# A change to a kernel

A Trainium2 kernel in raw Bass. Each change is traced through the code before it is run; then its result is given, and at the end why.

## The inputs

The reference program's inputs, by name, type and shape:

~~~text
x: float32 [6250, 256]
src: int32 [200000]
dst: int32 [200000]
edge_type_8: int32 [200000]
edge_weight1: float32 [200000, 1]
L0_gnn_weight: float32 [8, 256, 256]
L0_gnn_bias: float32 [256]
L1_gnn_Wq: float32 [256, 256]
L1_gnn_Wk: float32 [256, 256]
L1_gnn_Wv: float32 [256, 256]
L1_gnn_Wp: float32 [256, 256]
L1_gnn_bp: float32 [256]
L1_gnn_ln1_g: float32 [256]
L1_gnn_ln1_b: float32 [256]
L1_gnn_ln2_g: float32 [256]
L1_gnn_ln2_b: float32 [256]
L1_gnn_W1: float32 [256, 1024]
L1_gnn_b1: float32 [1024]
L1_gnn_W2: float32 [1024, 256]
L1_gnn_b2: float32 [256]
~~~

## The kernel

This version passes the check below. Parts that the changes do not touch are left out, as marked.

~~~python
from contextlib import ExitStack
import numpy as np
import concourse.bass as bass
from concourse import mybir
F32 = mybir.dt.float32
BF16 = mybir.dt.bfloat16
I32 = mybir.dt.int32
I16 = mybir.dt.int16
ALU = mybir.AluOpType
ACT = mybir.ActivationFunctionType
AX = mybir.AxisListType
P = 128
N, D, E = 6250, 256, 200000
REL, HEADS = 8, 8
HD = D // HEADS
# ... lines 16 to 35 left out
QUAD = 4
PAIR_T = T // 2
PAIRS = PAIR_T + W - 1
WALK = 2 * PAIRS
QUADS = WALK // QUAD
WALK_G = WALK // P
assert T % 2 == 0 and WALK % QUAD == 0 and WALK % P == 0
AW = D + HEADS
CH = P // HEADS
CHUNKS = WALK // CH
CHQ = CH // QUAD
ROW_RING = 3 * CHQ
ROW = 2 * D + HEADS
LAG_B = 2 * CHQ
# ... lines 50 to 56 left out
SCALE = 1.0 / float(np.sqrt(HD))
class Count:
    def __init__(self, sem):
        self.sem = sem
    def done(self, e, i):
        e.wait_ge(self.sem, i + 1)
    def free(self, e, i, ring):
        if i >= ring:
            e.wait_ge(self.sem, i - ring + 1)
class Chain:
    def __init__(self, e, sem):
        self.e, self.sem, self.n = e, sem, 0
    def __call__(self, ins):
        self.upto(self.add(ins))
    def add(self, ins):
        ins.then_inc(self.sem, 1)
        self.n += 1
        return self.n
# ... lines 75 to 77 left out
def staggered(chain, items, *steps):
    items = list(items)
    done = [[] for _ in steps]
    for n in range(len(items) + len(steps) - 1):
        for k, step in enumerate(steps):
            if 0 <= n - k < len(items):
                if k:
                    chain.upto(done[k - 1][n - k])
                ins = step(items[n - k])
                done[k].append(chain.add(ins) if ins is not None else 0)
    chain.upto(chain.n)
def build(nc, a, out):
    ctx = ExitStack()
    with ctx:
        def sb(name, cols, dt=F32, rows=P):
            return ctx.enter_context(nc.sbuf_tensor(name, [rows, cols], dt))
        def sem(name):
            return ctx.enter_context(nc.semaphore(name))
# ... lines 96 to 105 left out
        node_a = sb("node_a", (W + 1) * AW)
        EDGE_S = 12928
        big = sb("big", W * D + EDGE_S)
        node_b, edge_s = big[:, 0:W * D], big[:, W * D:]
        walk_s = sb("walk_s", 4 * WALK)
# ... lines 111 to 114 left out
        table = sb("table", (BLOCKS - 1) * BT + CC, I32)
        iota_q = sb("iota_q", 512)
        iota_p, neg_p, one_p = sb("iota_p", 1), sb("neg_p", 1), sb("one_p", 1)
        ident = sb("ident", P)
        early = sb("early", P + 512 + 256 + 480)
        ident_b = sb("ident_b", P, BF16)
        STATS = 3
        stats = sb("stats", STATS * 6)
        mv = sb("mv", W * 2)
        mv2 = sb("mv2", 2 * W * 2)
        rstd, nmr = sb("rstd", W), sb("nmr", W)
        pb = ctx.enter_context(nc.psum_tensor("pb", [P, 8, 512], F32))
        class Cut:
            def __init__(self, region):
                self.region, self.at = region, 0
            def __call__(self, cols, dt=F32):
                words = cols if dt in (F32, I32) else -(-cols // 2)
                piece = self.region[:, self.at:self.at + words]
                self.at += words
                assert self.at <= self.region.shape[1]
                return piece if dt == F32 else piece.bitcast(dt)[:, 0:cols]
        cut = Cut(early)
        tri, ones, iota_s = cut(P), cut(512), cut(512, I16)
        bias0 = cut(D)
        cut = Cut(node_a)
# ... lines 140 to 143 left out
        acc = node_a
        acc_w = node_a[:].rearrange("p (w d) -> p w d", w=W + 1)
        acc_q = node_a[:, AW:]
        cut = Cut(edge_s)
# ... lines 148 to 156 left out
        cut = Cut(node_b)
# ... lines 158 to 174 left out
        SUM_ROWS, SUM_HOTS, SORT_HOTS = 4, 5, 8
        sum_rows = node_b[:, 0:SUM_ROWS * 4 * D].rearrange("p (s k n) -> p s k n", s=SUM_ROWS, k=4)
        cut = Cut(walk_s)
# ... lines 178 to 186 left out
        stay_b = cut(W, BF16)[0:W, :]
        cut = Cut(node_a)
        DIGITS = (P, W)
        sort_rec = cut(T * REC).rearrange("p (j f) -> p j f", f=REC)
        sort_pos, sort_mask, sort_cum, sort_dig = (cut(T) for _ in range(4))
        cut = Cut(walk_s)
        sort_idx = cut(T, I32)
        sort_tot, sort_offs, sort_end = cut(P), cut(P), cut(P)
        unsorted = sb("unsorted", 1, I32)
        cut = Cut(edge_s)
        wqkv = cut(KC * 3 * D).rearrange("p (k n) -> p k n", k=KC)
        x1t = cut(2 * D).rearrange("p (s k n) -> p s k n", s=2, k=KC)
        kv_out = cut(2 * 2 * D).rearrange("p (s n) -> p s n", s=2)
        cut = Cut(node_b)
        recs = cut(WALK_G * P * REC).rearrange("p (g e f) -> p g e f", g=WALK_G, e=P)
        pen_out = cut(WALK_G * PENS, BF16).rearrange("p (g n) -> p g n", g=WALK_G)
        cut = Cut(edge_s)
        UG = -(-PAIR_T // P)
        pair_row, w_row, w_tmp, dst_i = cut(WALK), cut(WALK), cut(WALK), cut(WALK)
        u_row = cut(UG * P)
        pair_col, odd_col, u_col, t_col = cut(WALK_G), cut(WALK_G), cut(UG), cut(WALK_G)
        u_item, odd_i = cut(UG), cut(WALK_G, I32)
        u_int, t_int = cut(UG, I32), cut(WALK_G, I32)
        ends_out = cut(WALK_G * 2).rearrange("p (g f) -> p g f", f=2)
        ends_pad = cut(2)
        ends_in = cut(SPAN * 2).rearrange("p (k f) -> p k f", f=2)
        cont, whole = cut(SPAN), cut(SPAN)
        carry_out = cut(4 * SPAN)
        rows = big[:, 0:ROW_RING * QUAD * ROW].rearrange("p (s k n) -> p s k n", s=ROW_RING, k=QUAD)
        cut = Cut(big[:, ROW_RING * QUAD * ROW:])
        parts = cut(2 * QUAD * HEADS).rearrange("p (s n) -> p s n", s=2)
        picked, spans = cut(2 * CH).rearrange("p (s c) -> p s c", s=2), cut(2 * CH)
        far = cut(2)
        cut = Cut(early)
        hot_e = cut(2 * QUAD * P).rearrange("p (s n) -> p s n", s=2)
        off_b = cut(QUAD * P, BF16)
        factor = cut(HEADS)
        off_e = sb("off_e", QUAD * P, BF16)
        hot_t = sb("hot_t", 2 * QUAD * P)[:].rearrange("p (s n) -> p s n", s=2)
        score = sb("score", 2 * P)[:].rearrange("p (s n) -> p s n", s=2)
        fwd, top, peak = (sb(n, P) for n in ("fwd", "top", "peak"))
        below, expo = sb("below", P + 1), sb("expo", P + 1)
        pens = sb("pens", 2 * PENS, BF16)[:].rearrange("p (s n) -> p s n", s=2)
        carries = sb("carries", 2 * 4 * SPAN, rows=HEADS)[:].rearrange("p (s n) -> p s n", s=2)
        chain_out = sb("chain_out", 2 * 2 * SPAN, rows=HEADS)[:].rearrange("p (s n) -> p s n", s=2)
        lead_hot, lead_off = sb("lead_hot", LEADS), sb("lead_off", LEADS)
        sel_h, sel_c = sb("sel_h", HEADS), sb("sel_c", 2 * SPAN)[:].rearrange("p (s c) -> p s c", s=2)
        sel_t = sb("sel_t", P, rows=HEADS)
        cut = Cut(edge_s)
        wp = cut(KC * D).rearrange("p (k n) -> p k n", k=KC)
        w1 = cut(KC * FFN).rearrange("p (k n) -> p k n", k=KC)
        w2 = cut(FC * D).rearrange("p (k n) -> p k n", k=FC)
        vec = {n: cut(D) for n in ("bp", "ln1_g", "ln1_b", "ln2_g", "ln2_b", "b2")}
        b1c = cut(FC)
        att_t = cut(2 * D).rearrange("p (s k n) -> p s k n", s=2, k=KC)
        h1_t = cut(2 * KC * 512).rearrange("p (s k n) -> p s k n", s=2, k=KC)
        hid = [r.rearrange("p (k n) -> p k n", k=FC) for r in (cut(FC * 512), walk_s[:, 0:FC * 512])]
        CHUNK = 8
        recip = sb("recip", CHUNK * HEADS)
        roots_s = sb("roots_s", 2 * 3 * CHUNK)
        class Windows:
            def __init__(self, e, name, n):
                self.e, self.n, self.regs = e, n, [e.alloc_register(f"{name}{k}") for k in range(2 * n)]
            def load(self, q):
                r = self.regs[q % 2 * self.n:(q % 2 + 1) * self.n]
                self.e.reg_load(r, table[0:1, q * self.n:(q + 1) * self.n])
                return [self.e.snap(x, min_val=0, max_val=(W - 1) * AW) for x in r]
        s_meet = sem("s_meet")
        meets = {}
        def meet(e):
            k = meets[e] = meets.get(e, 0) + 1
            e.drain().then_inc(s_meet, 1)
            e.wait_ge(s_meet, 5 * k)
        engines = {n: [] for n in ("sync", "gpsimd", "scalar", "tensor", "vector")}
# ... lines 261 to 290 left out
        def turn_x(e, w):
# ... lines 292 to 294 left out
            for k in range(KC):
                ins = e.transpose(pb[:, 5, k * P:(k + 1) * P], x_in[:, x_slot(w), k * P:(k + 1) * P], ident[:])
# ... lines 297 to 319 left out
        def store_xt(e, n):
            w, half = divmod(n, 2)
# ... lines 322 to 324 left out
        def load_whole(e, to, d, landed):
            whole = d.shape[0] // P // P
            e.dma_start(to.rearrange("p (g e) -> p g e", e=P)[:, 0:whole, :],
                        d[0:whole * P * P].rearrange("(g p e) -> p g e", p=P, e=P)).then_inc(landed, 16)
        def load_rest(e, to, d, landed):
            v = to.rearrange("p (g e) -> p g e", e=P)
# ... lines 331 to 356 left out
        def make_consts(e):
# ... lines 358 to 360 left out
            c(e.memset(ident[:], 0.0))
            c(e.affine_select(out=ident[:], in_=ident[:], compare_op=ALU.not_equal, fill=1.0, base=0,
# ... lines 363 to 371 left out
            c(e.tensor_copy(ident_b[:], ident[:]))
# ... lines 373 to 380 left out
        def edges_float(e):
# ... lines 382 to 403 left out
            for src, sh, ms, to, one in ((c_c, None, P - 1, loc_c, 1),
                                         (pos_c, 8, None, hi_c, 0), (pos_c, None, 255, lo_c, 0)):
                c(e.tensor_copy(int_c, src))
                if sh is not None:
# ... lines 408 to 410 left out
                c(e.tensor_scalar(to, int_c, float(one), None, ALU.add))
        PACK_BANKS = (0, 1, 6, 7)
        def edges_turn(e):
# ... lines 414 to 421 left out
            for n, (v, g0) in enumerate(packs):
                if n >= 4:
                    e.wait_ge(s_cols, n - 3)
                for g in range(g0, min(g0 + 4, RAW_G)):
                    ins = e.transpose(pb[:, PACK_BANKS[n % 4], (g - g0) * P:(g - g0 + 1) * P],
                                      turned[v][1].rearrange("p (g e) -> p g e", e=P)[:, g, :], ident[:])
# ... lines 428 to 437 left out
        def edges_cols(e):
# ... lines 439 to 446 left out
            e.dma_start(bias0, a["L0_gnn_bias"].rearrange("(a d) -> a d", a=1).to_broadcast([P, D]))\
# ... lines 448 to 452 left out
            for n, (v, g0) in enumerate(packs):
                e.wait_ge(s_turned, n + 1)
                cols = min(T - g0 * P, 512)
                to = turned[v][2]
                e.activation(to[:, g0 * P:g0 * P + cols], pb[:, PACK_BANKS[n % 4], 0:cols], ACT.Copy)\
# ... lines 458 to 474 left out
        def order_io(e):
            for n, (src, _) in enumerate(passes):
# ... lines 477 to 480 left out
        def order_rank(e):
            c = Chain(e, s_sv)
            for n, digits in enumerate(DIGITS):
# ... lines 484 to 497 left out
                c(e.tensor_tensor(sort_offs[:, 0:digits], sort_end[:, 0:digits], pb[:, 1, 0:digits], ALU.subtract))
# ... lines 499 to 501 left out
                for d in range(digits):
                    c(e.tensor_scalar(sort_mask, sort_dig, float(d), None, ALU.is_equal))
                    c(e.tensor_tensor_scan(sort_cum, ones[:, 0:1].to_broadcast([P, T]), sort_mask,
# ... lines 505 to 508 left out
        def order_count(e):
            for n, digits in enumerate(DIGITS):
# ... lines 511 to 514 left out
        def order_move(e):
            for n, (_, to) in enumerate(passes):
                e.wait_ge(s_ranked, n + 1)
                for j in range(T):
                    e.indirect_dma_start(to.rearrange("t (e f) -> (t e) f", f=REC),
                                         bass.IndirectOffsetOnAxis(ap=sort_idx[:, j:j + 1], axis=0),
# ... lines 521 to 528 left out
        built, weighed, moved, kept, perms, placed, got, carried, parted = (Count(sem("s_" + n)) for n in (
            "built", "weighed", "moved", "kept", "perms", "placed", "got", "carried", "parted"))
        hot, summed, added = (Count(sem(n)) for n in ("s_hot", "s_summed", "s_added"))
# ... lines 532 to 540 left out
        def sealing(t, lag):
            b, r = divmod(t - lag, BT)
# ... lines 543 to 557 left out
        def l0_gather(e):
# ... lines 559 to 562 left out
            for i in range(ITEMS):
                q, k = divmod(i, 4)
# ... lines 565 to 567 left out
                e.indirect_dma_start(sum_rows[:, q % SUM_ROWS, k, :], None, xt_table,
                                     bass.IndirectOffsetOnAxis(ap=idx_all[:, i:i + 1], axis=0))\
                    .then_inc(s_rows[q % SUM_ROWS], 16)
        def l0_scalar(e):
            def weigh(t):
                built.done(e, t)
                moved.free(e, t, SORT_HOTS)
                for v, byte in enumerate((lo_c, hi_c, loc_c)):
                    ins = e.activation(hot_v[:, t % SORT_HOTS, v, :], hot_q[:, t % SORT_HOTS, :], ACT.Copy,
                                       scale=byte[:, t:t + 1])
# ... lines 578 to 587 left out
            def slot(t):
# ... lines 589 to 591 left out
                if b is not None:
                    keep(b)
                b = sealing(t, 20)
                if b is not None and b < BLOCKS - 1:
# ... lines 596 to 610 left out
        def l0_tensor(e):
# ... lines 612 to 620 left out
            def turn_pos(b):
                n = tiles_of(b)
                e.wait_ge(s_pos, b + 1)
                e.transpose(ps_pos[:, 0:n], pos_r[0:n, b % 2, :], ident[0:n, 0:n]).then_inc(s_post, 1)
            def sort(t):
                b, u = divmod(t, BT)
# ... lines 627 to 631 left out
                vals = hot_v[:, t % SORT_HOTS, :, :].rearrange("p v q -> p (v q)")
                e.matmul(pb[:, 0, 0:3 * P], hot_c[:, t % SORT_HOTS, 0:P], vals, start=(u == 0), stop=last,
                         skip_group_check=True)
                ins = e.matmul(pb[0:COLS - P, 1, 0:3 * P], hot_c[:, t % SORT_HOTS, P:COLS], vals, start=(u == 0),
                               stop=last, skip_group_check=True)
                ins.then_inc(moved.sem, 1)
            def place(b):
# ... lines 639 to 645 left out
                for to, terms in ((ps_idx, ((lo, 0), (hi, 1))), (ps_loc, ((loc, 0),))):
                    for n, (v, m) in enumerate(terms):
                        e.matmul(to, kept_b[:, 0, v], perm_b[:, m, 0, :], start=(n == 0), stop=False,
                                 skip_group_check=True)
                        e.matmul(to, kept_b[0:R, 1, v], perm_b[0:R, m, 1, :], start=False, stop=False,
                                 skip_group_check=True)
                        ins = e.matmul(to, before[:, v], part_perm[:, m, :], start=False, stop=(n == len(terms) - 1),
                                       skip_group_check=True)
# ... lines 654 to 660 left out
            def slot(t):
# ... lines 662 to 664 left out
                if b is not None:
                    place(b)
                b = sealing(t, 18)
                if b is not None and b < BLOCKS - 1:
# ... lines 669 to 694 left out
            def total(i):
                q, k = divmod(i, 4)
# ... lines 697 to 699 left out
                added.free(e, i, SUM_BANKS)
# ... lines 701 to 707 left out
        def l0_vector(e):
            win = Windows(e, "l0_win", QUAD)
            here = e.alloc_register("l0_base")
            c = Chain(e, s_rank)
            at = {}
# ... lines 713 to 728 left out
            def offsets(b):
# ... lines 730 to 737 left out
                c(e.tensor_tensor(new_w, pages, pages0, ALU.subtract))
                c(e.tensor_tensor_scan(end, ones[:, 0:W], new_w, 0.0, ALU.add, ALU.add))
                c.add(e.scalar_tensor_tensor(part_w, pages0, -float(P), then, ALU.mult, ALU.add))
                c(e.tensor_tensor(start_w, end, new_w, ALU.subtract))
# ... lines 742 to 749 left out
                c.add(e.tensor_tensor(diag_w[0:W, 0, :], ident[0:W, 0:W], new_w[0:W, :], ALU.mult))
                c(e.tensor_tensor(diag_w[0:W, 1, :], ident[0:W, 0:W], start_w[0:W, :], ALU.mult))
# ... lines 752 to 756 left out
                c.add(e.tensor_tensor(dest[:, b, :], dest[:, b, :], col_win, ALU.subtract))
# ... lines 758 to 785 left out
            def finish(b):
# ... lines 787 to 795 left out
                c.add(e.tensor_scalar(table[0:1, bass.ds(base_of(b), CC)], ps_wrow, float(W - 1), float(AW),
# ... lines 797 to 814 left out
            def hots(t):
                k = t % SORT_HOTS
                moved.free(e, t, SORT_HOTS)
# ... lines 818 to 820 left out
            def permute(b):
# ... lines 822 to 831 left out
                e.tensor_scalar(stay_b, ident[0:W, 0:W], stay[0:W, b:b + 1], None, ALU.mult).then_inc(perms.sem, 1)
            def collect(b):
                placed.done(e, b)
                at_b = base_of(b)
                e.tensor_copy(idx_all[:, bass.ds(at_b, CC)], ps_idx)
                e.tensor_copy(loc_all[:, bass.ds(at_b, CC)], ps_loc).then_inc(got.sem, 1)
            def slot(t):
# ... lines 839 to 841 left out
                if b is not None:
                    permute(b)
                b = sealing(t, 14)
                if b is not None:
                    collect(b)
                rank_part(t)
            def add(i):
                if i % QUAD == 0:
                    for k, w in enumerate(win.load(i // QUAD)):
                        at[i + k] = w
                summed.done(e, i)
                added.free(e, i, 1)
                to = acc[:, bass.ds(at[i], D)]
                e.tensor_tensor(to, to, pb[:, SUM_AT + i % SUM_BANKS, 0:D], ALU.add).then_inc(added.sem, 1)
# ... lines 856 to 873 left out
            for i in range(ITEMS):
                got.done(e, block_of(i))
                summed.free(e, i, SUM_HOTS)
# ... lines 877 to 895 left out
        def mid_io(e):
            e.wait_ge(s_xpad, 1)
            for k, ws in enumerate(chunks):
# ... lines 899 to 904 left out
            for n, name in enumerate(("L1_gnn_Wq", "L1_gnn_Wk", "L1_gnn_Wv")):
# ... lines 906 to 915 left out
        def mid_vector(e):
            c = Chain(e, s_n1)
            e.memset(x1[:, W - 1, :], 0.0).then_inc(s_xpad, 1)
            c(e.memset(acc_w[:, :, D:AW], 0.0))
# ... lines 920 to 942 left out
        def mid_tensor(e):
            def turn(w):
# ... lines 945 to 947 left out
                for k in range(KC):
                    ins = e.transpose(pb[:, w % 2, k * P:(k + 1) * P], x1[:, w, k * P:(k + 1) * P], ident[:])
                ins.then_inc(s_nt, 1)
            e.wait_ge(s_wq, 48)
            turn(0)
            for w in range(W):
                if w + 1 < W:
                    turn(w + 1)
# ... lines 956 to 992 left out
        def walk_io(e):
# ... lines 994 to 996 left out
            e.dma_start(u_col[:, 0:g].unsqueeze(2), last[0:g * P, :].rearrange("(g p) n -> p g n", p=P),
# ... lines 998 to 1014 left out
        def walk_gather(e):
# ... lines 1016 to 1022 left out
            for g in range(WALK_G):
                e.indirect_dma_start(recs[:, g, :, :].rearrange("p e f -> p (e f)"), None, edge_table,
                                     bass.IndirectOffsetOnAxis(ap=t_int[:, g:g + 1], axis=0))\
                    .then_inc(s_recin, 16)
        def walk_vector(e):
# ... lines 1028 to 1051 left out
            c(e.tensor_reduce(sel_h[:], ident[:].rearrange("p (c h) -> p h c", h=HEADS), AX.X, ALU.add))
            c(e.tensor_reduce(sel_c[:, 0, 0:CH], ident[:].rearrange("p (c h) -> p c h", h=HEADS), AX.X, ALU.add))
            c(e.tensor_copy(sel_c[:, 1, 0:CH], sel_c[:, 0, 0:CH][:, ::-1]))
            c(e.tensor_copy(sel_t[:].rearrange("p (c h) -> p c h", h=HEADS),
                            ident[0:HEADS, 0:HEADS].unsqueeze(1).to_broadcast([HEADS, CH, HEADS])))
# ... lines 1057 to 1059 left out
            for b in range(0, WALK, 512):
                n = min(WALK - b, 512)
                c(e.tensor_tensor(w_row[:, b:b + n], pair_row[:, b:b + n], pb[:, b // 512, 0:n], ALU.subtract))
            w_pair = w_row.rearrange("p (i k) -> p i k", k=2)[:, :, 0]
            c(e.tensor_scalar(table[0:1, 0:PAIRS], w_pair[0:1, :], float(AW), None, ALU.mult))
# ... lines 1065 to 1081 left out
            c(e.tensor_scalar(pen_out[:, :, 1:P], flag[:, :, 1:P], 1.0, -LOW, ALU.subtract, ALU.mult))
            for k in range(2):
                c(e.tensor_tensor(flag, node, ends_out[:, :, k:k + 1].to_broadcast([P, WALK_G, P]), ALU.is_equal))
                c(e.tensor_scalar(pen_out[:, :, P + 2 + k * P:P + 2 + (k + 1) * P], flag, 1.0, -LOW,
                                  ALU.subtract, ALU.mult))
# ... lines 1087 to 1097 left out
            c(e.tensor_scalar(base[:, 0, 1:SPAN], con[:, 1:SPAN], 1.0, -LOW, ALU.subtract, ALU.mult))
            c(e.tensor_scalar(base[:, 1, 1:CH], con[:, 1:CH][:, ::-1], 1.0, -LOW, ALU.subtract, ALU.mult))
            c(e.tensor_tensor(step[:, 0, 1:SPAN], con[:, 1:SPAN], who[:, 0:CH], ALU.mult))
            c(e.tensor_tensor(step[:, 1, 1:CH], con[:, 1:CH][:, ::-1], who[:, 1:CH][:, ::-1], ALU.mult))
            c(e.tensor_scalar(step[:, 0, 1:SPAN], step[:, 0, 1:SPAN], 1.0, -LOW, ALU.subtract, ALU.mult))
            c(e.tensor_scalar(step[:, 1, 1:CH], step[:, 1, 1:CH], 1.0, -LOW, ALU.subtract, ALU.mult))
            e.sem_inc(s_carry, 1)
        def walk_tensor(e):
            def spread(col, n):
                for g in range(n):
                    ins = e.matmul(pb[:, g // 4, (g % 4) * P:(g % 4 + 1) * P], col[:, g:g + 1].to_broadcast([P, P]),
                                   ident[:], start=True, stop=True)
                return ins
            e.wait_ge(s_ucol, 1)
            spread(u_col, UG).then_inc(s_urow, 1)
            e.wait_ge(s_tcol, 1)
            spread(t_col, WALK_G).then_inc(s_trow, 1)
            e.wait_ge(s_recin, 16 * WALK_G)
            for g in range(WALK_G):
                if g >= 4:
                    e.wait_ge(s_recc, 3 * (g - 3))
                for f in (DST, SRC, WGT):
                    ins = e.transpose(pb[:, 4 + g % 4, f * P:(f + 1) * P], recs[:, g, :, f], ident[:])
                ins.then_inc(s_rect, 1)
        def walk_scalar(e):
            for g in range(WALK_G):
                e.wait_ge(s_rect, g + 1)
                for f, to in ((DST, dst_i), (SRC, src_i), (WGT, wgt_i)):
                    e.activation(to[:, g * P:(g + 1) * P], pb[:, 4 + g % 4, f * P:(f + 1) * P], ACT.Copy)\
                        .then_inc(s_recc, 1)
        phase(sync=walk_io, gpsimd=walk_gather, vector=walk_vector, tensor=walk_tensor, scalar=walk_scalar)
        s_kv = [sem(f"s_kv{k}") for k in range(ROW_RING)]
        x_spread, x_off, x_hot_t, x_q, x_mul, x_red, x_score = (Count(sem("s_x_" + n)) for n in (
            "spread", "off", "hot_t", "q", "mul", "red", "score"))
        x_off_e = Count(sem("s_x_off_e"))
        x_tab = [sem("s_x_tab0"), sem("s_x_tab1")]
        x_turn, x_pick, x_far, x_chain, x_given, x_below, x_exp, x_back, x_weight, x_lead, x_scaled = (
            Count(sem("s_c_" + n)) for n in ("turn", "pick", "far", "chain", "given", "below", "exp", "back",
# ... lines 1136 to 1142 stand in the diff
        def chunk_at(n, lag):
            g, r = divmod(n - lag, CHQ)
            return g if r == 0 and 0 <= g < CHUNKS else None
        def at_quad(n):
            return n if 0 <= n < QUADS else None
        def x_tables(e):
            for g in range(CHUNKS):
                x_below.free(e, g, 2)
                for h in range(HEADS):
                    e.dma_start(pens[h::HEADS, g % 2, :], pen_table[g * CH:(g + 1) * CH, :]).then_inc(x_tab[g % 2], 16)
                x_chain.free(e, g, 2)
                e.dma_start(carries[:, g % 2, :], carry_table[g:g + 1, :].to_broadcast([HEADS, 4 * SPAN]))\
                    .then_inc(x_tab[g % 2], 16)
        def tables_in(e, g):
            e.wait_ge(x_tab[g % 2], 16 * (HEADS + 1) * (g // 2 + 1))
        def x_gather(e):
            for q in range(QUADS):
                x_sum.free(e, 2 * q + 1, 2 * ROW_RING)
                for k in range(QUAD):
                    i = q * QUAD + k
                    e.indirect_dma_start(rows[:, q % ROW_RING, k, 0:2 * D], None, kv_table,
                                         bass.IndirectOffsetOnAxis(ap=src_i[:, i:i + 1], axis=0))\
                        .then_inc(s_kv[q % ROW_RING], 16)
        def x_tensor(e):
            win = Windows(e, "x_pwin", 2)
            def spread(q):
                x_off.free(e, q, 1)
                for k in range(QUAD):
                    i = q * QUAD + k
                    ins = e.matmul(pb[:, 4, k * P:(k + 1) * P], dl_b[:, i:i + 1].to_broadcast([P, P]),
                                   ident_b[:], start=True, stop=True)
                ins.then_inc(x_spread.sem, 1)
            def take_q(q):
                at = win.load(q)
                x_hot_t.done(e, q)
                x_mul.free(e, q, 2)
                for k in range(QUAD):
                    ins = e.matmul(pb[:, q % 2 * 2 + k // 2, k % 2 * D:(k % 2 + 1) * D],
                                   hot_t[:, q % 2, k * P:(k + 1) * P], acc_q[:, bass.ds(at[k // 2], D)],
                                   start=True, stop=True)
                ins.then_inc(x_q.sem, 1)
# ... lines 1184 to 1191 stand in the diff
                                       rows[:, q % ROW_RING, i, D:ROW], start=(k == 0), stop=(k == 1))
                    ins.then_inc(x_sum.sem, 1)
            spread(0)
            for n in range(SLOTS):
                g = chunk_at(n, CHQ + 1)
                if g is not None:
                    x_score.done(e, g * CHQ + CHQ - 1)
                    x_below.free(e, g, 1)
                    x_weight.free(e, g, 1)
                    e.transpose(ps_turn, score[:, g % 2, :], ident[:]).then_inc(x_turn.sem, 1)
                if at_quad(n + 1) is not None:
                    spread(n + 1)
                if at_quad(n) is not None:
                    take_q(n)
                g = chunk_at(n, CHQ + 1)
                if g is not None:
                    x_pick.done(e, g)
                    e.matmul(ps_far, ident[0:HEADS, 0:HEADS], carries[:, g % 2, 0:2 * SPAN], start=True, stop=False,
                             skip_group_check=True)
                    e.matmul(ps_far.rearrange("p (s c) -> p s c", s=2)[:, :, 1:SPAN], sel_h[:], picked, start=False,
                             stop=True, skip_group_check=True).then_inc(x_far.sem, 1)
                g = chunk_at(n, CHQ + 2)
                if g is not None:
                    x_chain.done(e, g)
                    e.matmul(ps_given, sel_t[:], chain_out[:, g % 2, :], start=True, stop=True).then_inc(x_given.sem, 1)
                g = chunk_at(n, CHQ + 3)
                if g is not None:
# ... lines 1219 to 1224 stand in the diff
        def x_scalar(e):
            def hot_of(q):
                x_spread.done(e, q)
                x_hot_t.free(e, q, 1)
                e.activation(off_b, pb[:, 4, :], ACT.Abs, bias=neg_p[:]).then_inc(x_off.sem, 1)
                x_off.done(e, q)
                x_q.free(e, q, 2)
                e.activation(hot_t[:, q % 2, :], off_b, ACT.Relu, bias=one_p[:], scale=-1.0).then_inc(x_hot_t.sem, 1)
            def hot_from(q):
                x_hot.free(e, q, 1)
                for k in range(QUAD):
                    i = q * QUAD + k
                    ins = e.activation(off_e[:, k * P:(k + 1) * P], iota_q[:, 0:P], ACT.Abs, bias=dl_f[:, i:i + 1],
                                       scale=-1.0)
                ins.then_inc(x_off_e.sem, 1)
                x_off_e.done(e, q)
                x_sum.free(e, 2 * q + 1, 4)
                e.activation(hot_e[:, q % 2, :], off_e[:], ACT.Relu, bias=one_p[:], scale=-1.0)\
                    .then_inc(x_hot.sem, 1)
            def lead_of(g):
                q = g * CHQ
                x_hot_t.done(e, q)
                x_weight.free(e, g, LEADS)
                e.activation(lead_hot[:, g % LEADS:g % LEADS + 1], hot_t[:, q % 2, 0:1], ACT.Copy)
                e.activation(lead_off[:, g % LEADS:g % LEADS + 1], hot_t[:, q % 2, 0:1], ACT.Identity, bias=one_p[:], scale=-1.0)\
                    .then_inc(x_lead.sem, 1)
            hot_of(0)
            lead_of(0)
            for n in range(SLOTS):
                g = chunk_at(n, LAG_B)
                if g is not None:
                    x_back.done(e, g)
                    at = g * CHQ % ROW_RING
                    x_sum.free(e, 2 * (g * CHQ + CHQ) - 1, 2 * ROW_RING)
                    e.activation(rows[:, at:at + CHQ, :, 2 * D:ROW],
                                 ps_back.rearrange("p (s k h) -> p s k h", s=CHQ, k=QUAD), ACT.Copy)
                    x_scaled.free(e, g, 1)
# ... lines 1262 to 1267 stand in the diff
                if g is not None:
                    lead_of(g)
                g = chunk_at(n, CHQ + 3)
                if g is not None:
# ... lines 1272 to 1279 stand in the diff
            ats = {}
            def multiply(q):
                x_q.done(e, q)
                e.wait_ge(s_kv[q % ROW_RING], 16 * QUAD * (q // ROW_RING + 1))
                keys = rows[:, q % ROW_RING, :, 0:D].rearrange("p (b k) n -> p b k n", b=2)
                e.tensor_tensor(keys, keys, pb[:, q % 2 * 2:q % 2 * 2 + 2, :].rearrange("p b (k n) -> p b k n", k=2),
                                ALU.mult).then_inc(x_mul.sem, 1)
            def reduce(q):
                x_mul.done(e, q)
                x_score.free(e, q, 2)
                e.tensor_reduce(parts[:, q % 2, :].rearrange("p (k h) -> p k h", h=HEADS),
                                rows[:, q % ROW_RING, :, 0:D].rearrange("p k (h d) -> p k h d", d=HD),
                                AX.X, ALU.add).then_inc(x_red.sem, 1)
            def score_of(q):
                x_red.done(e, q)
                g, s = divmod(q, CHQ)
                x_turn.free(e, g, 2)
                e.scalar_tensor_tensor(score[:, g % 2, s * QUAD * HEADS:(s + 1) * QUAD * HEADS]
                                       .rearrange("p (k h) -> p k h", h=HEADS),
                                       parts[:, q % 2, :].rearrange("p (k h) -> p k h", h=HEADS), SCALE,
# ... lines 1300 to 1316 stand in the diff
                    x_scaled.done(e, q // CHQ)
                to = acc[:, bass.ds(ats[i], AW)]
                e.scalar_tensor_tensor(to, to, same_w[:, i:i + 1], pb[:, 5 + j, 0:AW], ALU.mult, ALU.add)\
                    .then_inc(x_add.sem, 1)
            def within(g):
                tables_in(e, g)
                x_turn.done(e, g)
                c(e.tensor_tensor_scan(fwd[:], pens[:, g % 2, 0:P], ps_turn, LOW, ALU.add, ALU.max))
                c(e.tensor_tensor_scan(top[:, ::-1], pens[:, g % 2, 1:P + 1][:, ::-1], fwd[:, ::-1], LOW,
                                       ALU.add, ALU.max))
                x_far.free(e, g, 1)
                e.tensor_tensor(picked, sel_c[:, :, 0:CH], top[:, 0::P - 1][:, ::-1].unsqueeze(2).to_broadcast([P, 2, CH]),
                                ALU.mult).then_inc(x_pick.sem, 1)
            def chain(g):
                x_far.done(e, g)
                x_given.free(e, g, 2)
                x_chain.free(e, g, 1)
                e.tensor_tensor_scan(chain_out[:, g % 2, :], carries[:, g % 2, 2 * SPAN:], ps_far,
                                     chain_out[:, (g + 1) % 2, CH:SPAN], ALU.add, ALU.max).then_inc(x_chain.sem, 1)
            def peaks(g):
                x_given.done(e, g)
                c(e.tensor_tensor(spans.rearrange("p (s c) -> p s c", s=2), sel_c[:, :, 0:CH],
                                  ps_given.rearrange("p (s c) -> p s c", s=2)[:, :, 0:CH], ALU.mult))
                c(e.tensor_reduce(far, spans.rearrange("p (s c) -> p s c", s=2), AX.X, ALU.add))
                c(e.scalar_tensor_tensor(peak[:], pens[:, g % 2, P + 2:2 * P + 2], far[:, 0:1], top[:],
                                         ALU.add, ALU.max))
                c(e.scalar_tensor_tensor(peak[:], pens[:, g % 2, 2 * P + 2:3 * P + 2], far[:, 1:2], peak[:],
                                         ALU.add, ALU.max))
                x_exp.free(e, g, 1)
                e.tensor_tensor(below[:, P:P + 1], far[:, 0:1], peak[:, 0:1], ALU.subtract)
                e.tensor_tensor(below[:, 0:P], ps_turn, peak[:], ALU.subtract).then_inc(x_below.sem, 1)
# ... lines 1348 to 1373 stand in the diff
                g = chunk_at(n, CHQ + 2)
                if g is not None:
# ... lines 1376 to 1383 stand in the diff
        f_att, f_turn, f_turned, f_proj, f_z, f_h1, f_w1, f_gelu, f_w2, f_y, f_out = (
            Count(sem("s_f_" + n)) for n in ("att", "turn", "turned", "proj", "z", "h1", "w1", "gelu", "w2", "y",
                                             "out"))
        s_store = sem("s_store")
        groups = [list(range(w, min(w + 4, W))) for w in range(0, W, 4)]
        STEPS = len(chunks) + 4
        def chunk(n):
            return chunks[n] if 0 <= n < len(chunks) else []
        def groups_of(n):
            return [g for g, ws in enumerate(groups) if ws[0] in chunk(n)]
        turns = {}
        for n in range(STEPS):
            for key in [("h1", w) for w in chunk(n - 2)] + [("att", w) for w in chunk(n)]:
                turns[key] = len(turns)
        def f_io(e):
            def load_x1(k):
                lo, hi = chunks[k][0], chunks[k][-1] + 1
                e.dma_start(x1[:, lo:hi, :], x1_store[lo * P:hi * P, :].rearrange("(w p) d -> p w d", p=P))\
                    .then_inc(s_xall[k], 16)
            e.dma_start(wp, a["L1_gnn_Wp"].rearrange("(k p) n -> p k n", p=P)).then_inc(s_fw0, 16)
            for n in vec:
                e.dma_start(vec[n], a["L1_gnn_" + n].rearrange("(a d) -> a d", a=1).to_broadcast([P, D]))\
                    .then_inc(s_fw0, 16)
            load_x1(0)
            e.dma_start(w1, a["L1_gnn_W1"].rearrange("(k p) n -> p k n", p=P)).then_inc(s_fw, 16)
            e.dma_start(b1c, a["L1_gnn_b1"].rearrange("(k p) -> p k", p=P), allow_slow_non_contiguous=True)\
                .then_inc(s_fw, 16)
            e.dma_start(w2, a["L1_gnn_W2"].rearrange("(k p) n -> p k n", p=P)).then_inc(s_fw, 16)
            for k in range(1, len(chunks)):
# ... lines 1413 to 1417 left out
        def f_vector(e):
# ... lines 1419 to 1437 left out
            def roots(n):
                now = [(k, ws) for k, ws in enumerate((chunk(n), chunk(n - 2), chunk(n - 3))) if ws]
# ... lines 1440 to 1461 left out
            def attention(ws):
                n = len(ws)
                den = recip[:, 0:n * HEADS]
                c(e.tensor_scalar(den.rearrange("p (w h) -> p w h", h=HEADS), acc_w[:, ws[0]:ws[-1] + 1, D:AW],
                                  1e-30, None, ALU.max))
                c(e.reciprocal(den, den))
                for i, w in enumerate(ws):
                    v = z(w).rearrange("p (h d) -> p h d", h=HEADS)
                    e.tensor_tensor(v, v, den[:, i * HEADS:(i + 1) * HEADS].unsqueeze(2)
                                    .to_broadcast([P, HEADS, HD]), ALU.mult).then_inc(f_att.sem, 1)
# ... lines 1472 to 1499 left out
        def f_tensor(e):
            e.wait_ge(s_fw0, 16 * (1 + len(vec)))
            def turn(what, w):
                t = turns[what, w]
                f_turned.free(e, t, 2)
                for k in range(KC):
                    ins = e.transpose(pb[:, t % 2, k * P:(k + 1) * P], acc_w[:, w, k * P:(k + 1) * P], ident[:])
                ins.then_inc(f_turn.sem, 1)
            def net_in(g):
                ws = groups[g]
                cols = len(ws) * P
                for w in ws:
                    f_h1.done(e, w)
                    turn("h1", w)
                f_turned.done(e, turns["h1", ws[-1]])
                for f in range(FC):
                    m = g * FC + f
                    f_gelu.free(e, m, 2)
# ... lines 1518 to 1521 left out
            def net_out(g):
                f_gelu.done(e, g * FC + FC - 1)
                for i, w in enumerate(groups[g]):
                    f_y.free(e, w, 2)
# ... lines 1526 to 1529 left out
            def project(ws):
                for i, w in enumerate(ws):
                    for v in ws[i:i + 2] if i == 0 else ws[i + 1:i + 2]:
                        f_att.done(e, v)
                        turn("att", v)
                    f_turned.done(e, turns["att", w])
                    f_z.free(e, w, 2)
# ... lines 1537 to 1551 left out
        def f_scalar(e):
            e.wait_ge(s_fw, 48)
            def net(g):
                ws = groups[g]
                cols = len(ws) * P
                for i, w in enumerate(ws):
                    t = turns["h1", w]
                    f_turn.done(e, t)
                    f_w1.free(e, g * FC + FC - 1, 2 * FC)
# ... lines 1561 to 1563 left out
                for f in range(FC):
# ... lines 1565 to 1567 left out
                    e.activation(hid[g % 2][:, f, 0:cols], pb[:, 4 + (g * FC + f) % 2, 0:cols], ACT.Gelu,
                                 bias=b1c[:, f:f + 1]).then_inc(f_gelu.sem, 1)
            for n in range(STEPS):
                for g in groups_of(n - 2):
                    net(g)
                for w in chunk(n):
                    t = turns["att", w]
                    f_turn.done(e, t)
                    f_proj.free(e, w, 2)
# ... lines 1577 to 1584 left out
        def run(e, name):
            for todo in engines[name]:
                if todo is not None:
# ... lines 1588 to 1621 left out
~~~

## The check

Each version is built for the chip and then run in the instruction-level simulator with its race detector on. The run must end, and the outputs must be finite and agree with the reference within bounds. A version can fail by a data race, a semaphore race, a deadlock, NaN or inf, wrong values, a read of memory that it has not written, or a refusal by the build. The simulator fills memory that was never written with NaN and refuses most reads of bytes that still belong to an earlier tile.

## Change 1, to the kernel above

~~~diff
--- before.py
+++ after.py
@@ -1136,7 +1136,7 @@
                                              "weight", "lead", "scaled"))
         x_hot, x_msg, x_sum, x_add = (Count(sem("s_x_" + n)) for n in ("hot", "msg", "sum", "add"))
         s_ck = sem("s_ck")
-        ps_turn, ps_back = pb[:, 7, 0:P], pb[:, 7, P:2 * P]
+        ps_turn, ps_back = pb[:, 7, 0:P], pb[:, 6, 512 - P:512]
         ps_far, ps_given = pb[0:HEADS, 7, 2 * P:2 * P + 2 * SPAN], pb[:, 7, 2 * P + 40:2 * P + 40 + 2 * SPAN]
         ps_grow = pb[:, 7, 2 * P + 80:2 * P + 80 + HEADS]
         SLOTS = QUADS + LAG_B + 1
@@ -1184,8 +1184,12 @@
             def scatter(q):
                 x_hot.done(e, q)
                 x_msg.done(e, q)
+                if q % CHQ == 0:
+                    x_weight.done(e, q // CHQ)
                 for j in range(2):
                     x_add.free(e, 2 * q + j, 2)
+                    if j == 1 and q % CHQ == CHQ - 1 and q < QUADS - 1:
+                        x_weight.done(e, q // CHQ + 1)
                     for k in range(2):
                         i = 2 * j + k
                         ins = e.matmul(pb[:, 5 + j, 0:AW], hot_e[:, q % 2, i * P:(i + 1) * P],
@@ -1219,6 +1223,9 @@
                     x_exp.done(e, g)
                     e.matmul(ps_grow, expo[0:HEADS, P:P + 1].to_broadcast([HEADS, P]), ident[0:HEADS, 0:HEADS],
                              start=True, stop=True)
+                    if g:
+                        x_msg.done(e, g * CHQ - 1)
+                        x_add.done(e, 2 * (g * CHQ - 1) - 1)
                     e.transpose(ps_back, expo[:, 0:P], ident[:]).then_inc(x_back.sem, 1)
                 if at_quad(n - LAG_B) is not None:
                     scatter(n - LAG_B)
@@ -1262,6 +1269,8 @@
                     x_lead.done(e, g)
                     e.activation(factor, ps_grow, ACT.Identity, bias=lead_off[:, g % LEADS:g % LEADS + 1],
                                  scale=lead_hot[:, g % LEADS:g % LEADS + 1]).then_inc(x_weight.sem, 1)
+                if at_quad(n + 1 - LAG_B) is not None:
+                    hot_from(n + 1 - LAG_B)
                 if at_quad(n + 1) is not None:
                     hot_of(n + 1)
                 g = chunk_at(n + 1, 0)
@@ -1272,8 +1281,6 @@
                     x_below.done(e, g)
                     x_back.free(e, g, 1)
                     e.activation(expo[:], below[:], ACT.Exp).then_inc(x_exp.sem, 1)
-                if at_quad(n + 1 - LAG_B) is not None:
-                    hot_from(n + 1 - LAG_B)
         def x_vector(e):
             win = Windows(e, "x_vwin", 2)
             c = Chain(e, s_ck)
@@ -1300,17 +1307,20 @@
                                        wgt_i[:, q * QUAD:(q + 1) * QUAD].unsqueeze(2).to_broadcast([P, QUAD, HEADS]),
                                        ALU.mult, ALU.add).then_inc(x_score.sem, 1)
             def messages(q):
-                g = q // CHQ
+                g, s = divmod(q, CHQ)
                 x_weight.done(e, g)
+                if q:
+                    x_sum.done(e, 2 * q - 1)
                 e.wait_ge(s_kv[q % ROW_RING], 16 * QUAD * (q // ROW_RING + 1))
                 vals = rows[:, q % ROW_RING, :, D:2 * D].rearrange("p k (h d) -> p k h d", h=HEADS)
-                e.tensor_tensor(vals, vals, rows[:, q % ROW_RING, :, 2 * D:ROW].unsqueeze(3)
-                                .to_broadcast([P, QUAD, HEADS, HD]), ALU.mult).then_inc(x_msg.sem, 1)
+                weights = ps_back[:, s * QUAD * HEADS:(s + 1) * QUAD * HEADS].rearrange("p (k h) -> p k h", h=HEADS)
+                e.tensor_tensor(vals, vals, weights.unsqueeze(3).to_broadcast([P, QUAD, HEADS, HD]), ALU.mult)\
+                    .then_inc(x_msg.sem, 1)
+            def targets(q):
+                for k, w in enumerate(win.load(q)):
+                    ats[2 * q + k] = w
             def add(q, j):
                 i = 2 * q + j
-                if j == 0:
-                    for k, w in enumerate(win.load(q)):
-                        ats[2 * q + k] = w
                 x_sum.done(e, i)
                 x_add.free(e, i, 1)
                 if q % CHQ == 0 and j == 0:
@@ -1348,26 +1358,25 @@
             def rescale(g):
                 x_weight.done(e, g)
                 x_add.free(e, 2 * g * CHQ, 1)
-                at = win.load(g * CHQ)[0]
-                to = acc[:, bass.ds(at, AW)]
+                to = acc[:, bass.ds(ats[2 * g * CHQ], AW)]
                 vals, dens = to[:, 0:D].rearrange("p (h d) -> p h d", h=HEADS), to[:, D:AW]
                 e.tensor_tensor(vals, vals, factor.unsqueeze(2).to_broadcast([P, HEADS, HD]), ALU.mult)
                 e.tensor_tensor(dens, dens, factor, ALU.mult).then_inc(x_scaled.sem, 1)
             for n in range(SLOTS + 1):
                 if at_quad(n - 1) is not None:
                     multiply(n - 1)
+                if at_quad(n - 2) is not None:
+                    score_of(n - 2)
                 g = chunk_at(n, CHQ + 3)
                 if g is not None:
                     peaks(g)
                 g = chunk_at(n, LAG_B + 1)
                 if g is not None:
                     rescale(g)
-                if at_quad(n - LAG_B - 1) is not None:
-                    add(n - LAG_B - 1, 0)
                 if at_quad(n - 1) is not None:
                     reduce(n - 1)
                 if at_quad(n - LAG_B - 1) is not None:
-                    add(n - LAG_B - 1, 1)
+                    add(n - LAG_B - 1, 0)
                 g = chunk_at(n, CHQ + 1)
                 if g is not None:
                     within(g)
@@ -1376,8 +1385,10 @@
                     chain(g)
                 if at_quad(n - LAG_B) is not None:
                     messages(n - LAG_B)
-                if at_quad(n - 1) is not None:
-                    score_of(n - 1)
+                if at_quad(n - LAG_B - 1) is not None:
+                    add(n - LAG_B - 1, 1)
+                if at_quad(n - LAG_B) is not None:
+                    targets(n - LAG_B)
         phase(sync=x_tables, gpsimd=x_gather, scalar=x_scalar, tensor=x_tensor, vector=x_vector)
         s_fw0, s_fw = sem("s_fw0"), sem("s_fw")
         s_fc, s_rooted, s_vars = sem("s_fc"), sem("s_rooted"), sem("s_vars")
~~~

### Trace

1. The diff, hunk by hunk.
 - `ps_back` moves from bank 7, columns 128:256, to bank 6, columns 384:512.
 - `scatter` gains `x_weight` waits, at q%4==0 and before j==1 when q%4==3.
 - The transpose into `ps_back` gains `x_msg` and `x_add` waits for g>0.
 - `hot_from(n+1-LAG_B)` moves to before `hot_of` on Scalar.
 - `messages` reads weights from `ps_back` instead of `rows[..., 2*D:ROW]` and gains an `x_sum` wait.
 - Window loads move to `targets(q)`, and `rescale` uses `ats[2*g*CHQ]`.
 - The Vector slot is reordered: `score_of(n-2)` sits after multiply, `add(.,0)` after reduce, `add(.,1)` after messages, and `targets` comes last.

2. Constants: CH=16, CHQ=4, LAG_B=8, ROW_RING=12, AW=264. Scatter j=1 writes `pb[:, 5 + j, 0:AW]`, which is bank 6, columns 0:264. `ps_back` at 384:512 does not overlap in bytes but shares the bank. The Trainium skill's PSUM page makes any two engines in one bank and quadrant a collision, reads against reads included. Every bank-6 access must therefore be ordered.

3. PE transpose of chunk g (slot n=4g+7) against Vector. Vector's earlier bank-6 accesses are `messages` up to q=4g-1 and `add(.,1)` up to q=4g-2. The new waits are `x_msg.done(e, g * CHQ - 1)`, exactly messages(4g-1), and `x_add.done(e, 2 * (g * CHQ - 1) - 1)`, index 8g-3, which is add(4g-2,1). For g=1 these are message 3 and add index 5 = add(2,1). The next scatter, 4g-1, is issued after the transpose in the same slot, so add(4g-1,1) has no data yet. Both are covered. At g=0 no scatter has run and nothing in this phase reads the bank.

4. Scalar copy of `ps_back` (slot 4g+8) against PE. Could scatter(4g-1) j=1, queued right behind the transpose, write bank 6 during the copy? For q=3, `x_weight.done(e, q // CHQ + 1)` waits for weight 1. That increment sits on the `factor` activation, after the copy in Scalar's strict FIFO. For q=0, `x_weight.done(e, 0)` precedes both banks. The final q=QUADS-1 has no following chunk and needs no wait. Closed.

5. Scalar copy against Vector reads of bank 6. messages(4g) waits `x_weight.done(e, g)`. add(4g-1,1) waits `x_sum` for scatter(4g-1,1), which itself waited for weight g. Earlier Vector reads finished before the transpose (step 3). No read against read remains.

6. Vector `messages` against PE scatter. messages(q) waits `x_sum.done(e, 2 * q - 1)`, so scatter(q-1,1) has finished. The next bank-6 write is scatter(q,1), behind `x_msg.done(e, q)`, or the transpose, behind message 4g-1. For q=5: sum index 9 is scatter(4,1), and scatter(5) waits message 5. add(q,1) is released before scatter(q+1,1) by `x_add.free(e, 2 * q + j, 2)`, for q+1=6: 2*6+1-2+1=12, so adds 0..11 are complete, including add(5,1).

7. Do scatter's `start=(k == 0)` matmuls destroy the weights in bank 6? The PSUM page says that the flag clears bits, not data, and bytes outside the output stay readable. Each scatter group is two adjacent matmuls, and the transpose falls between closed groups. The chunk's weights survive the scatters issued before the next transpose, and no sum loses a partial.

8. Scatter still reads `rows[..., D:ROW]`, denominators included, which Scalar copies. `messages` no longer touches those columns. The wait at q%4==0 orders the copy for PE, and later quads inherit it in PE order. The ring reuse wait `x_sum.free(e, 2 * (g * CHQ + CHQ) - 1, 2 * ROW_RING)` stays: for g=3 it needs 31-24+1=8 sums, so quads 0..3 are finished before slots 0..3 are rewritten.

9. Operand of `messages`. `ps_back[:, s*32:(s+1)*32]` becomes [P,4,8], broadcast to [P,4,8,32], matching `vals`. One input is PSUM and one SBUF, both fp32, with output in SBUF. The page allows one PSUM tensor input. The order (s,k,h) equals the copy's `"p (s k h)"`. Values agree.

10. Deadlock around slot 4g+7. The PE transpose needs `x_exp(g)`, messages(4g-1) and add(4g-2,1). Vector slot 4g+7 runs multiply(4g+6), score_of(4g+5), peaks(g), reduce, add(4g-2,0), messages(4g-1), add(4g-2,1). Their PE inputs come from slot 4g+6 or earlier: x_q 4g+6, x_given g, sums up to 8g-3. Scalar slot 4g+7 runs hot_from(4g), needing x_sum >= 8g-2, met in PE slot 4g+6; then hot_of(4g+8), whose spread is issued in PE slot 4g+7 before the transpose; then lead_of and exp.
 `lead_of(g+2)` has its wait on LEADS, whose value is left out; its place relative to the weight step is unchanged.
 PE scatter(4g-1) j=1 then waits weight g, at the head of Scalar slot 4g+8. That needs `x_back(g)`, already issued, and `x_scaled.free(e, g, 1)`, met by rescale(g-1) in Vector slot 4g+5. No cycle.
 Afterwards messages(4g) needs weight g and sum 8g-1, both reachable before PE reaches scatter(4g).

11. Delayed `score_of`. Reduce(q), slot q+1, waits for score q-2, done in slot q, so the two-deep `parts` holds. PE transposes `ps_turn` for g in slot 4g+5 after `x_score` 4g+3. Vector does score_of(4g+3) in slot 4g+5 behind multiply(4g+4), fed by PE slot 4g+4, so it is reachable. Vector's within(g) comes after it and does not block it. The last score_of is at n=QUADS+1, inside the range.

12. Moved `hot_from(q)`. It waits `x_sum.free(e, 2 * q + 1, 4)`, i.e. 2q-2 sums, so scatter(q-2) has released `hot_e[q%2]`. Those scatters lie two PE slots behind the one that needs the following `hot_of`, so placing it first cannot starve take_q.

13. Registers. targets(q) runs at the end of slot q+8. rescale and both adds of q run in slot q+9, before targets(q+1). For g=0, `ats[0]` is filled in slot 8 and rescale(0) runs in slot 9. The two register sets alternate, so no snapped value is overwritten before use. add(QUADS-1,.) is at n=QUADS+8, within SLOTS+1=QUADS+10 trips.

14. Bank 7 after the move. `ps_grow` is written after `x_exp(g)`, past the peaks reads. Scalar reads it after `x_back(g)`, and PE completes matmuls in program order, so `ps_grow` has landed although the increment is on the bank-6 transpose. The next bank-7 write, `ps_turn` of g+1, waits `x_weight.free(e, g, 1)`. Vector's next bank-7 read follows that transpose.

15. Weighing. No data, bank or semaphore fault and no cycle was found in the printed lines, and the arithmetic is the same. The riskiest new access is PE's scatter(4g-1) j=1 in bank 6 beside Scalar's `ps_back` copy, closed by `x_weight.done(e, q // CHQ + 1)`. Its Vector counterpart is closed by `x_sum.done(e, 2 * q - 1)` and `x_msg.done(e, g * CHQ - 1)`. The remaining doubt lies in lines left out, such as LEADS. The forecast is that the version passes.

Verdict before the run: it passes the check (chance of passing: 90 in 100).

### Result

The version passed the check. It also gave the right result on a Trainium2 chip.

## Why change 1 passed

A near version failed with a data race:

~~~text
PsumBankConflict: PSUM bank conflict (core 0): DVE READ(pb) and the earlier PE WRITE(pb) both use PSUM bank 6, partitions 0-31, and nothing orders them: the earlier instruction is PE instruction #5942 and engine DVE is only synchronized with PE instructions through #5940.
Prior Instruction I-54251 :  PE Matmult out=[dt.float32@pb_set+3072:[[4096, 128], [1, 264]]] in=[dt.float32@big_set+3896:[[25472, 128], [1, 264]], dt.float32@early_set+896:[[1376, 128], [1, 128]]] start_tensor_calc=False stop_tensor_calc=True tile_size=(128, 128) tile_position=(0, 0)  update:S[s_x_sum]++1
[cut]
~~~

From that version to this one (the hunks that bear on the fault; 10 others are left out):

~~~diff
--- before.py
+++ after.py
@@ -1317,4 +1310,6 @@
                 g, s = divmod(q, CHQ)
                 x_weight.done(e, g)
+                if q:
+                    x_sum.done(e, 2 * q - 1)
                 e.wait_ge(s_kv[q % ROW_RING], 16 * QUAD * (q // ROW_RING + 1))
                 vals = rows[:, q % ROW_RING, :, D:2 * D].rearrange("p k (h d) -> p k h d", h=HEADS)
~~~

The tightest point is Vector reading the weights from bank 6 while PE accumulates `pb[:, 5 + j, 0:AW]` with j=1 in the same bank. The columns, 384:512 and 0:264, do not overlap. The deciding rule is the bank × quadrant rule of the skill's PSUM page, and the message applies it as well.

`messages(q)` is issued before `add(q-1,1)`, so that add's `x_sum` wait comes too late to protect it. The line that holds is `x_sum.done(e, 2 * q - 1)`. Scatter(q,1) in turn waits for `x_msg.done(e, q)`.

The near version lacks exactly that wait. Its PE write is at `pb_set+3072`, which is 6 × 512, and updates `s_x_sum`. Operand offset 3896 = 7 × 520 + 256 gives ring slot 1, i=3, hence a scatter j=1 with q%12 = 1. The Vector read is likely messages(2) against scatter(1,1). For messages(1), `within(1)` had already waited on the `x_turn` of PE slot 9, behind scatter(0). In slot 10, `chain(1)` waits only on `x_far` of PE slot 9, ahead of scatter(1). "Only synchronized … through #5940" fits add(1,0), which waits for the j=0 group.

The copy of `ps_back` is kept apart by the `x_weight` waits in `scatter`, and the transpose by its `x_msg` and `x_add` waits. Removing those was not run.

The trace in hindsight. The forecast was right. Step 6 decided it: it names `x_sum.done(e, 2 * q - 1)` as the order between messages(q) and scatter(q-1,1), and the near run fails on that kind of pair without it. Steps 3 to 5 close the remaining bank-6 pairs. Recounted: 8g-3 is add(4g-2,1); 2*6+1-2+1=12 covers add(5,1); 31-24+1=8 in step 8; 8g-2 in step 10. Step 10 left the value of LEADS open, as those lines are left out; the pass settles that no deadlock arose. Step 15 named the scatter beside Scalar's copy as riskiest and the Vector pair as its counterpart; the near run exercised only the latter.

To carry over. When an operand moves into a PSUM bank that another engine still accumulates into, check every read of it against every write of that bank, whatever the columns. Check too that the protecting wait is issued before the read, since here `add(q-1,1)` waits for the same sum only after `messages(q)`.
